# First full version of a pre-norm GNN layer in hand-synchronised Bass: edge messages, sorted segment sum through a pair table, and a pipelined node phase with variable extra windows

A Trainium2 kernel in raw Bass, reviewed for correctness before it was run.

## The reference

~~~python
import numpy as np
import jax
import jax.numpy as jnp
def _softmax(x, axis=-1):
    return jax.nn.softmax(x, axis=axis)
def _gelu(x):
    return jax.nn.gelu(x, approximate=True)
def _silu(x):
    return jax.nn.silu(x)
def _sigmoid(x):
    return jax.nn.sigmoid(x)
def _layernorm(x, axis=-1, eps=1e-05):
    m = jnp.mean(x, axis=axis, keepdims=True)
    v = jnp.var(x, axis=axis, keepdims=True)
    return (x - m) / jnp.sqrt(v + eps)
def _scatter_add(tgt, idx, src, axis=0):
    return tgt.at[idx].add(src)
def _segment_sum(src, seg, n):
    return jax.ops.segment_sum(src, seg, n)
kernel_name = 'mk_gnn_preln_d1_gnn_r64_f679d0'
def setup_inputs(seed: int=0):
    np.random.seed(seed)
    _w = jnp.asarray
    def _rec_inputs():
        import jax
        import jax.numpy as jnp
        _gk = jax.random.key(seed)
        x = -0.0003713 + 1 * jax.random.normal(jax.random.fold_in(_gk, 1), (100000, 128), jnp.float32)
        src = jax.random.randint(jax.random.fold_in(_gk, 2), (50000,), 0, 100000, jnp.int32)
        dst = jnp.minimum((100000 * jax.random.uniform(jax.random.fold_in(_gk, 3), (50000,)) ** 2.0).astype(jnp.int32), 99999)
        _o = jnp.argsort(dst, stable=True)
        src = src[_o]
        dst = dst[_o]
        edge_attr_16 = -5.3897e-05 + 0.999841 * jax.random.normal(jax.random.fold_in(_gk, 12), (50000, 16), jnp.float32)
        edge_type_2 = jax.random.randint(jax.random.fold_in(_gk, 13), (50000,), 0, 2, jnp.int32)
        return (x, src, dst, edge_attr_16, edge_type_2)
    x, src, dst, edge_attr_16, edge_type_2 = _rec_inputs()
    def _L0_gnn_setup():
        import jax, jax.numpy as jnp
        import numpy as np
        N = 100000
        E = 25000
        IN_DIM = 128
        EDGE_DIM = 16
        HID = 128
        MSG_IN = IN_DIM + EDGE_DIM + 2
        LN_EPS = 1e-05
        def _layernorm(x, gamma, beta):
            mu = jnp.mean(x, axis=-1, keepdims=True)
            var = jnp.mean(jnp.square(x - mu), axis=-1, keepdims=True)
            return (x - mu) * jax.lax.rsqrt(var + LN_EPS) * gamma + beta
        key = jax.random.key(seed)
        ks = jax.random.split(key, 16)
        s = 1.0 / np.sqrt(MSG_IN)
        s2 = 1.0 / np.sqrt(HID)
        s3 = 1.0 / np.sqrt(IN_DIM)
        return {'h': jax.random.normal(ks[0], (N, IN_DIM), dtype=jnp.float32), 'e_feat': jax.random.normal(ks[1], (E, EDGE_DIM), dtype=jnp.float32), 'src': jax.random.randint(ks[2], (E,), 0, N, dtype=jnp.int32), 'dst': jax.random.randint(ks[3], (E,), 0, N, dtype=jnp.int32), 'e_type': jax.random.randint(ks[4], (E,), 0, 2, dtype=jnp.int32), 'W1': jax.random.uniform(ks[5], (MSG_IN, HID), jnp.float32, -s, s), 'b1': jax.random.uniform(ks[6], (HID,), jnp.float32, -s, s), 'W2': jax.random.uniform(ks[7], (HID, HID), jnp.float32, -s2, s2), 'b2': jax.random.uniform(ks[8], (HID,), jnp.float32, -s2, s2), 'Ws': jax.random.uniform(ks[9], (IN_DIM, HID), jnp.float32, -s3, s3), 'bs': jax.random.uniform(ks[10], (HID,), jnp.float32, -s3, s3), 'gamma': jnp.ones((HID,), jnp.float32), 'beta': jnp.zeros((HID,), jnp.float32)}
    _L0_gnn_all = _L0_gnn_setup()
    _L0_gnn_in = {k: v for k, v in _L0_gnn_all.items() if k in ('W1', 'b1', 'W2', 'b2', 'Ws', 'bs', 'gamma', 'beta')}
    del _L0_gnn_all
    return {'x': x, 'src': src, 'dst': dst, 'edge_attr_16': edge_attr_16, 'edge_type_2': edge_type_2, 'L0_gnn_W1': _L0_gnn_in['W1'], 'L0_gnn_b1': _L0_gnn_in['b1'], 'L0_gnn_W2': _L0_gnn_in['W2'], 'L0_gnn_b2': _L0_gnn_in['b2'], 'L0_gnn_Ws': _L0_gnn_in['Ws'], 'L0_gnn_bs': _L0_gnn_in['bs'], 'L0_gnn_gamma': _L0_gnn_in['gamma'], 'L0_gnn_beta': _L0_gnn_in['beta']}
def reference(x, src, dst, edge_attr_16, edge_type_2, L0_gnn_W1, L0_gnn_b1, L0_gnn_W2, L0_gnn_b2, L0_gnn_Ws, L0_gnn_bs, L0_gnn_gamma, L0_gnn_beta):
    import jax
    import jax.numpy as jnp
    def _L0_gnn_ref(h, e_feat, src, dst, e_type, W1, b1, W2, b2, Ws, bs, gamma, beta):
        import jax, jax.numpy as jnp
        import numpy as np
        N = 100000
        E = 25000
        IN_DIM = 128
        EDGE_DIM = 16
        HID = 128
        MSG_IN = IN_DIM + EDGE_DIM + 2
        LN_EPS = 1e-05
        def _layernorm(x, gamma, beta):
            mu = jnp.mean(x, axis=-1, keepdims=True)
            var = jnp.mean(jnp.square(x - mu), axis=-1, keepdims=True)
            return (x - mu) * jax.lax.rsqrt(var + LN_EPS) * gamma + beta
        onehot = jax.nn.one_hot(e_type, 2, dtype=jnp.float32)
        z = jnp.concatenate([h[src], e_feat, onehot], axis=-1)
        m = jax.nn.relu(z @ W1 + b1) @ W2 + b2
        m_sum = jax.ops.segment_sum(m, dst, num_segments=N)
        out = h @ Ws + bs + m_sum
        out = jax.nn.relu(out)
        return _layernorm(out, gamma, beta)
    h = jnp.maximum(_layernorm(x, axis=-1), 0.0)
    x = x + _L0_gnn_ref(h, edge_attr_16, src, dst, edge_type_2, L0_gnn_W1, L0_gnn_b1, L0_gnn_W2, L0_gnn_b2, L0_gnn_Ws, L0_gnn_bs, L0_gnn_gamma, L0_gnn_beta)
    return x
_drawn_inputs = setup_inputs
def setup_inputs(seed=0):
    import zlib
    import numpy as np
    out = dict(_drawn_inputs(seed))
    spreads = {'L0_gnn_gamma': (1.0, 0.2), 'L0_gnn_beta': (0.0, 0.1)}
    factors = {}
    for name, (base, spread) in spreads.items():
        noise = np.random.default_rng([zlib.crc32(name.encode()), seed]).standard_normal(out[name].shape)
        drawn = base * np.exp(spread * noise) if base else spread * noise
        out[name] = jnp.asarray(drawn.astype(out[name].dtype))
    for name, factor in factors.items():
        out[name] = (out[name] * factor).astype(out[name].dtype)
    return out
~~~

## The kernel

A first version; none has passed the check yet.

The kernel runs the layer in two phases on five hand-synchronised engines. The edge phase gathers node rows, normalises them, runs the two-layer message MLP and stores the messages with their destinations in DRAM in edge order. A histogram built from one-hot matmuls gives every pair of 128-node tiles the start of its message range and a count of extra double windows. The node phase loads those windows, forms 0/1 selection matrices and accumulates bias, self term and messages in PSUM, then applies ReLU, the layer norm and the residual, with steps interleaved so that engines work on neighbouring blocks.

~~~python
from contextlib import ExitStack
import numpy as np
import concourse.bass as bass
from concourse import mybir
P = 128
D = 128
N = 100000
E = 50000
EF = 16
TYPES = 2
G = 4
BLK = G * P
EB = -(-E // BLK)
ET = EB * G
EP = EB * BLK
NB = -(-N // BLK)
NP = NB * BLK
PAIR = 2 * P
PAIRS = NP // PAIR
ROW = D + 4
DST = D
QL = 32
QH = -(-PAIRS // QL)
PAIR_BITS, QL_BITS = 8, 5
EPS = 1e-5
U = 8
R = 4
PEEL = 1
C_ID = 0
C_SLOT = C_ID + P
C_BASE = C_SLOT + PAIR
C_QL = C_BASE + PAIRS
C_TRI = C_QL + QL
C_ROWS = C_TRI + P
C_TYPE = C_ROWS + P
C_EPS = C_TYPE + 1
C_END = C_EPS + 1
assert 1 << PAIR_BITS == PAIR and 1 << QL_BITS == QL and QH <= P
class Step:
    def __init__(self, turn, slot):
        self.turn, self.slot = turn, slot
    @property
    def n(self):
        return self.turn * U + self.slot
    def back(self, k):
        return Step(self.turn + (self.slot - k) // U, (self.slot - k) % U)
    def use(self, ring):
        return self.turn * (U // ring) + self.slot // ring
    def exists(self, total):
        return not isinstance(self.turn, int) or 0 <= self.n < total
def run_blocks(eng, total, lag, step):
    turns = total // U
    for n in range(PEEL * U):
        step(Step(n // U, n % U))
    with eng.Fori(PEEL, turns) as turn:
        for slot in range(U):
            step(Step(turn, slot))
    for n in range(turns * U, total + lag):
        step(Step(n // U, n % U))
def build(nc, x, src, dst, dst_next, type_rows, ef_rows, w1, b1, w2, b2, ws, bs, gamma, beta, consts, out):
    f32, bf16, i32 = mybir.dt.float32, mybir.dt.bfloat16, mybir.dt.int32
    ALU, ACT = mybir.AluOpType, mybir.ActivationFunctionType
    AX = mybir.AxisListType
    messages = nc.dram_tensor("messages", (EP + 2 * P, ROW), f32, kind="Internal").ap()
    msg_store = messages[0:EP, :].rearrange("(p b g) r -> b p g r", p=P, g=G)
    x_rows = x.rearrange("(b q p k) d -> b p q (k d)", q=2, p=P, k=2)
    out_rows = out.rearrange("(b q p k) d -> b p q (k d)", q=2, p=P, k=2)
    ctx = ExitStack()
    with ctx:
        def sb(name, shape, dt=f32):
            return ctx.enter_context(nc.sbuf_tensor(name, shape, dt))
        def pb(name, shape, dt=f32):
            return ctx.enter_context(nc.psum_tensor(name, shape, dt))
        def sem(name):
            return ctx.enter_context(nc.semaphore(name))
        cst = sb("cst", [P, C_END])
        ident = cst[:, C_ID:C_ID + P]
        slot_of = cst[:, C_SLOT:C_SLOT + PAIR]
        tri = cst[:, C_TRI:C_TRI + P]
        w1_x = sb("w1_x", [D, D])
        w1_e = sb("w1_e", [TYPES + EF, D])
        w2_sb = sb("w2_sb", [D, D])
        ws_sb = sb("ws_sb", [D, D])
        b1_col = sb("b1_col", [D, 1])
        b2_bc = sb("b2_bc", [P, D])
        bs_bc = sb("bs_bc", [P, BLK])
        gamma_bc = sb("gamma_bc", [P, D])
        beta_bc = sb("beta_bc", [P, D])
        pick_rows = sb("pick_rows", [P, P], bf16)
        bs_parts = sb("bs_parts", [P, BLK], bf16)
        bs_hi = sb("bs_hi", [P, BLK], bf16)
        bs_rest = sb("bs_rest", [P, BLK])
        src_sb = sb("src_sb", [P, ET], i32)
        dst_sb = sb("dst_sb", [P, ET], i32)
        next_sb = sb("next_sb", [P, ET], i32)
        dst_f = sb("dst_f", [P, ET])
        next_f = sb("next_f", [P, ET])
        q_int = sb("q_int", [P, 2, ET], i32)
        q_f = sb("q_f", [P, 2, ET])
        hot_h = sb("hot_h", [P, ET, QH], bf16)
        hot_l = sb("hot_l", [P, ET, QL], bf16)
        falls = sb("falls", [P, 2])
        ones = sb("ones", [P, P])
        count = sb("count", [QH, QL])
        upto = sb("upto", [QH, QL])
        total = sb("total", [QH, 2])
        offset = sb("offset", [QH, 2])
        is_sorted = sb("is_sorted", [QH, 2])
        tab_f = sb("tab_f", [QH, QL, 2])
        tab_i = sb("tab_i", [QH, QL, 2], i32)
        table = sb("table", [1, QH * QL * 2], i32)
        pad_rows = sb("pad_rows", [P, 2, ROW])
        xg = sb("xg", [P, U, G, D])
        idx = sb("idx", [P, U, G], i32)
        ty = sb("ty", [TYPES, R, BLK], i32)
        ez = sb("ez", [TYPES + EF, R, BLK])
        msg = sb("msg", [P, R, G, ROW])
        stats = sb("stats", [P, G, 6])
        moments = sb("moments", [P, 2, G, 2])
        std = sb("std", [P, 2, G])
        rstd = sb("rstd", [P, G])
        xn = sb("xn", [P, 2, G, D])
        hT = sb("hT", [D, 2, BLK])
        tT = sb("tT", [D, 2, BLK])
        xb = sb("xb", [P, U, G, D])
        win = sb("win", [P, R, 2, ROW])
        sel = sb("sel", [P, 2, 2, PAIR])
        win_x = sb("win_x", [P, 4, 2, ROW])
        sel_x = sb("sel_x", [P, 4, 2, PAIR])
        r = sb("r", [P, R, G, D])
        stats2 = sb("stats2", [P, G, 6])
        moments2 = sb("moments2", [P, 2, G, 2])
        std2 = sb("std2", [P, 2, G])
        rstd2 = sb("rstd2", [P, G])
        y = sb("y", [P, R, G, D])
        ps_t = [pb(f"ps_t{i}", [D, BLK]) for i in range(2)]
        ps_z = [pb(f"ps_z{i}", [D, BLK]) for i in range(2)]
        ps_m = [pb(f"ps_m{i}", [P, BLK]) for i in range(2)]
        ps_q = pb("ps_q", [QH, BLK])
        s_idx = sem("src_loaded")
        s_lists = sem("dst_loaded")
        s_cst = sem("consts_loaded")
        s_w = sem("weights_loaded")
        s_gather = [sem(f"gathered{i}") for i in range(U)]
        s_ez = [sem(f"edge_feats_loaded{i}") for i in range(R)]
        s_ty = [sem(f"types_loaded{i}") for i in range(R)]
        s_mst = [sem(f"messages_stored{i}") for i in range(R)]
        s_pad = sem("pad_rows_stored")
        s_tab = sem("table_ready")
        s_x = [sem(f"x_loaded{i}") for i in range(U)]
        s_win = [sem(f"windows_loaded{i}") for i in range(R)]
        s_winx = [sem(f"extra_windows_loaded{i}") for i in range(4)]
        s_out = [sem(f"out_stored{i}") for i in range(R)]
        s_set = sem("setup_chain")
        s_fill = sem("fills_done")
        s_bias = sem("bias_parts_ready")
        s_hot = sem("one_hots_ready")
        s_hist = sem("histogram_ready")
        s_tot = sem("totals_ready")
        s_off = sem("offsets_ready")
        s_tabi = sem("table_computed")
        e_idx = sem("edge_indices")
        e_stats = sem("edge_stats")
        e_mom = sem("edge_moments")
        e_std = sem("edge_std")
        e_rstd = sem("edge_rstd")
        e_norm = sem("edge_normed")
        e_type = sem("edge_types_hot")
        e_tr = sem("edge_transposed")
        e_h = sem("edge_hT")
        e_z = sem("edge_z")
        e_t = sem("edge_tT")
        e_m = sem("edge_m")
        e_msg = sem("edge_msg")
        n_stats = sem("node_stats")
        n_mom = sem("node_moments")
        n_std = sem("node_std")
        n_rstd = sem("node_rstd")
        n_norm = sem("node_normed")
        n_tr = sem("node_transposed")
        n_h = sem("node_hT")
        n_sel = sem("node_sel")
        n_xb = sem("node_x_beta")
        n_u = sem("node_u")
        n_r = sem("node_r")
        n_stats2 = sem("node_stats2")
        n_mom2 = sem("node_moments2")
        n_std2 = sem("node_std2")
        n_rstd2 = sem("node_rstd2")
        n_cen = sem("node_centred")
        n_y = sem("node_y")
        x_sel = [sem(f"extra_sel{i}") for i in range(4)]
        x_used = [sem(f"extra_used{i}") for i in range(4)]
        def extra_slot(s, q):
            return 2 * (s.slot % 2) + q
        def load_table(eng, s):
            row = table[0:1, bass.ds(s.n * 4, 4)]
            _, v = nc.values_load_multi_w_load_instructions(
                row, engines=[eng.engine], min_val=0, max_val=EP,
                skip_runtime_bounds_check_because="the table's entries are at most EP by its construction")
            return v
        block = ctx.enter_context(nc.Block())
        @block.sync
        def _(sp):
            sp.dma_start(src_sb[:, :], src).then_inc(s_idx, 16)
            sp.dma_start(dst_sb[:, :], dst).then_inc(s_lists, 16)
            sp.dma_start(next_sb[:, :], dst_next).then_inc(s_lists, 16)
            sp.dma_start(cst[:, :], consts).then_inc(s_cst, 16)
            sp.dma_start(w1_x[:, :], w1[0:D, :]).then_inc(s_w, 16)
            sp.dma_start(w1_e[0:TYPES, :], w1[D + EF:D + EF + TYPES, :]).then_inc(s_w, 16)
            sp.dma_start(w1_e[TYPES:TYPES + EF, :], w1[D:D + EF, :]).then_inc(s_w, 16)
            sp.dma_start(w2_sb[:, :], w2).then_inc(s_w, 16)
            sp.dma_start(b1_col[:, :], b1).then_inc(s_w, 16)
            sp.dma_start(b2_bc[:, :], b2.partition_broadcast(P)).then_inc(s_w, 16)
            sp.dma_start(ws_sb[:, :], ws).then_inc(s_w, 16)
            sp.dma_start(bs_bc[:, :], bs.partition_broadcast(P)).then_inc(s_w, 16)
            sp.dma_start(gamma_bc[:, :], gamma.partition_broadcast(P)).then_inc(s_w, 16)
            sp.dma_start(beta_bc[:, :], beta.partition_broadcast(P)).then_inc(s_w, 16)
            def edge_step(s):
                if s.exists(EB):
                    if s.back(R).exists(EB):
                        sp.wait_ge(e_z, s.back(R).n + 1)
                    sp.dma_start(ty[:, s.slot % R, :], type_rows[bass.ds(s.n, 1), :, :].rearrange("a t e -> (a t) e"))\
                      .then_inc(s_ty[s.slot % R], 16)
                    sp.dma_start(ez[TYPES:, s.slot % R, :], ef_rows[bass.ds(s.n, 1), :, :].rearrange("a t e -> (a t) e"))\
                      .then_inc(s_ez[s.slot % R], 16)
                m = s.back(3)
                if m.exists(EB):
                    sp.wait_ge(e_msg, m.n + 1)
                    sp.dma_start(msg_store[bass.ds(m.n, 1), :, :, :].rearrange("a p g r -> (a p) g r"),
                                 msg[:, m.slot % R, :, :]).then_inc(s_mst[m.slot % R], 16)
            run_blocks(sp, EB, 3, edge_step)
            sp.wait_ge(s_fill, 1)
            sp.dma_start(messages[EP:EP + 2 * P, :].rearrange("(p k) r -> p k r", k=2), pad_rows[:, :, :])\
              .then_inc(s_pad, 16)
            sp.wait_ge(s_tabi, 1)
            sp.dma_start(table[:, :].rearrange("o (a b) -> o a b", a=QH), tab_i[:, :, :].rearrange("a b c -> a (b c)"))\
              .then_inc(s_tab, 16)
            sp.wait_ge(s_tab, 16)
            sp.wait_ge(s_pad, 16)
            for i in range(R):
                sp.wait_ge(s_mst[i], 16 * len(range(i, EB, R)))
            doubles = [sp.alloc_register(f"sp_doubles{i}") for i in range(4)]
            for reg in doubles:
                sp.reg_mov(reg, 0)
            def node_step(s):
                if s.exists(NB):
                    free = s.back(U)
                    if free.exists(NB):
                        sp.wait_ge(n_y, free.n + 1)
                    sp.dma_start(xb[:, s.slot, :, :].rearrange("p (q k) d -> p q (k d)", q=2),
                                 x_rows[bass.ds(s.n, 1), :, :, :].rearrange("a p q f -> (a p) q f")).then_inc(s_x[s.slot], 16)
                    v = load_table(sp, s)
                    if s.back(R).exists(NB):
                        sp.wait_ge(n_u, s.back(R).n + 1)
                    for q in range(2):
                        sp.dma_start(win[:, s.slot % R, q, :], messages[bass.ds(v[2 * q], P), :])\
                          .then_inc(s_win[s.slot % R], 16)
                    for q in range(2):
                        es = extra_slot(s, q)
                        with sp.If(v[2 * q + 1] > 0):
                            with sp.Fori(0, v[2 * q + 1]) as c:
                                sp.wait_ge(x_used[es], sp.snap(doubles[es]))
                                first = nc.s_assert_within(
                                    v[2 * q] + P + c * (2 * P), 0, EP,
                                    skip_runtime_bounds_check_because="windows past the first start before EP")
                                sp.dma_start(win_x[:, es, :, :],
                                             messages[bass.ds(first, 2 * P), :]
                                             .rearrange("(k p) r -> p k r", k=2)).then_inc(s_winx[es], 16)
                                sp.reg_add(doubles[es], doubles[es], 1)
                o = s.back(6)
                if o.exists(NB):
                    sp.wait_ge(n_y, o.n + 1)
                    sp.dma_start(out_rows[bass.ds(o.n, 1), :, :, :].rearrange("a p q f -> (a p) q f"),
                                 y[:, o.slot % R, :, :].rearrange("p (q k) d -> p q (k d)", q=2)).then_inc(s_out[o.slot % R], 16)
            run_blocks(sp, NB, 6, node_step)
            for i in range(R):
                sp.wait_ge(s_out[i], 16 * len(range(i, NB, R)))
        @block.gpsimd
        def _(pool):
            nc.gpsimd.memset(pad_rows[:, :, :], -1.0).then_inc(s_fill, 1)
            pool.wait_ge(s_idx, 16)
            def edge_step(s):
                free = s.back(U)
                if free.exists(EB):
                    pool.wait_ge(e_norm, free.n + 1)
                nc.gpsimd.tensor_copy(idx[:, s.slot, :], src_sb[:, bass.ds(s.n * G, G)]).then_inc(e_idx, 1)
                pool.wait_ge(s_idx, 16)
                pool.wait_ge(e_idx, s.n + 1)
                for g in range(G):
                    pool.indirect_dma_start(
                        out=xg[:, s.slot, g, :], out_offset=None, in_=x,
                        in_offset=bass.IndirectOffsetOnAxis(ap=idx[:, s.slot, g:g + 1], axis=0),
                    ).then_inc(s_gather[s.slot], 16)
            run_blocks(pool, EB, 0, edge_step)
            pool.wait_ge(s_w, 160)
            def node_step(s):
                pool.wait_ge(n_norm, s.n + 1)
                nc.gpsimd.tensor_tensor(xb[:, s.slot, :, :], xb[:, s.slot, :, :],
                                        beta_bc[:, :].unsqueeze(1).to_broadcast([P, G, D]), ALU.add).then_inc(n_xb, 1)
            run_blocks(pool, NB, 0, node_step)
        @block.scalar
        def _(act):
            act.wait_ge(s_w, 160)
            act.wait_ge(s_cst, 16)
            def standard_deviation(to, of):
                return nc.scalar.activation(to, of, ACT.Sqrt, bias=cst[:, C_EPS:C_EPS + 1])
            def edge_step(s):
                if s.exists(EB):
                    act.wait_ge(e_mom, s.n + 1)
                    standard_deviation(std[:, s.slot % 2, :], moments[:, s.slot % 2, :, 1]).then_inc(e_std, 1)
                h = s.back(1)
                if h.exists(EB):
                    act.wait_ge(e_tr, h.n + 1)
                    if h.back(2).exists(EB):
                        act.wait_ge(e_z, h.back(2).n + 1)
                    nc.scalar.activation(hT[:, h.slot % 2, :], ps_t[h.slot % 2][:, :], ACT.Relu).then_inc(e_h, 1)
                z = s.back(2)
                if z.exists(EB):
                    act.wait_ge(e_z, z.n + 1)
                    if z.back(2).exists(EB):
                        act.wait_ge(e_m, z.back(2).n + 1)
                    nc.scalar.activation(tT[:, z.slot % 2, :], ps_z[z.slot % 2][:, :], ACT.Relu, bias=b1_col[:, 0:1])\
                      .then_inc(e_t, 1)
            run_blocks(act, EB, 2, edge_step)
            def node_step(s):
                if s.exists(NB):
                    act.wait_ge(n_mom, s.n + 1)
                    standard_deviation(std[:, s.slot % 2, :], moments[:, s.slot % 2, :, 1]).then_inc(n_std, 1)
                h = s.back(1)
                if h.exists(NB):
                    act.wait_ge(n_tr, h.n + 1)
                    if h.back(2).exists(NB):
                        act.wait_ge(n_u, h.back(2).n + 1)
                    else:
                        act.wait_ge(e_z, EB)
                    nc.scalar.activation(hT[:, h.slot % 2, :], ps_t[h.slot % 2][:, :], ACT.Relu).then_inc(n_h, 1)
                f = s.back(3)
                if f.exists(NB):
                    act.wait_ge(n_mom2, f.n + 1)
                    standard_deviation(std2[:, f.slot % 2, :], moments2[:, f.slot % 2, :, 1]).then_inc(n_std2, 1)
                u = s.back(2)
                if u.exists(NB):
                    act.wait_ge(n_u, u.n + 1)
                    if u.back(R).exists(NB):
                        act.wait_ge(n_y, u.back(R).n + 1)
                    nc.scalar.activation(r[:, u.slot % R, :, :].rearrange("p g d -> p (g d)"), ps_m[u.slot % 2][:, :],
                                         ACT.Relu).then_inc(n_r, 1)
            run_blocks(act, NB, 3, node_step)
        @block.vector
        def _(dve):
            chain = [0]
            def link(ins):
                chain[0] += 1
                ins.then_inc(s_set, 1)
                dve.wait_ge(s_set, chain[0])
            nc.vector.memset(msg[:, :, :, :], 0.0)
            link(nc.vector.memset(ones[:, :], 1.0))
            dve.wait_ge(s_w, 160)
            dve.wait_ge(s_cst, 16)
            nc.vector.tensor_copy(pick_rows[:, :], cst[:, C_ROWS:C_ROWS + P])
            link(nc.vector.tensor_copy(bs_hi[:, :], bs_bc[:, :]))
            nc.vector.tensor_copy(bs_parts[0:32, :], bs_hi[0:32, :])
            link(nc.vector.tensor_tensor(bs_rest[:, :], bs_bc[:, :], bs_hi[:, :], ALU.subtract))
            link(nc.vector.tensor_copy(bs_hi[:, :], bs_rest[:, :]))
            nc.vector.tensor_copy(bs_parts[32:64, :], bs_hi[32:64, :])
            link(nc.vector.tensor_tensor(bs_rest[:, :], bs_rest[:, :], bs_hi[:, :], ALU.subtract))
            nc.vector.tensor_copy(bs_parts[64:96, :], bs_rest[64:96, :])
            nc.vector.tensor_copy(bs_parts[96:128, :], bs_rest[96:128, :]).then_inc(s_bias, 1)
            dve.wait_ge(s_lists, 32)
            nc.vector.tensor_scalar(q_int[:, 0, :], dst_sb[:, :], PAIR_BITS + QL_BITS, None, ALU.arith_shift_right)
            nc.vector.tensor_scalar(q_int[:, 1, :], dst_sb[:, :], PAIR_BITS, QL - 1, ALU.arith_shift_right,
                                    ALU.bitwise_and)
            nc.vector.tensor_copy(dst_f[:, :], dst_sb[:, :])
            link(nc.vector.tensor_copy(next_f[:, :], next_sb[:, :]))
            nc.vector.tensor_copy(q_f[:, :, :], q_int[:, :, :])
            link(nc.vector.tensor_tensor(next_f[:, :], next_f[:, :], dst_f[:, :], ALU.is_lt))
            nc.vector.tensor_reduce(falls[:, 0:1], next_f[:, :], axis=AX.X, op=ALU.add)
            nc.vector.tensor_reduce(falls[:, 1:2], next_f[:, :], axis=AX.X, op=ALU.add)
            for hot, k, n in ((hot_h, 0, QH), (hot_l, 1, QL)):
                last = nc.vector.tensor_tensor(hot[:, :, :], q_f[:, k, :].unsqueeze(2).to_broadcast([P, ET, n]),
                                               cst[:, C_QL:C_QL + n].unsqueeze(1).to_broadcast([P, ET, n]), ALU.is_equal)
            last.then_inc(s_hot, 1)
            def edge_step(s):
                if s.exists(EB):
                    dve.wait_ge(s_gather[s.slot], (s.turn + 1) * (16 * G))
                    for g in range(G):
                        last = nc.vector.bn_stats(stats[:, g, :], xg[:, s.slot, g, :])
                    last.then_inc(e_stats, 1)
                n = s.back(1)
                if n.exists(EB):
                    dve.wait_ge(e_std, n.n + 1)
                    nc.vector.reciprocal(rstd[:, :], std[:, n.slot % 2, :]).then_inc(e_rstd, 1)
                if s.exists(EB):
                    dve.wait_ge(s_cst, 16)
                    dve.wait_ge(e_stats, s.n + 1)
                    for g in range(G):
                        last = nc.vector.bn_aggr(moments[:, s.slot % 2, g, :], stats[:, g, :])
                    last.then_inc(e_mom, 1)
                if n.exists(EB):
                    if n.back(2).exists(EB):
                        dve.wait_ge(e_tr, n.back(2).n + 1)
                    dve.wait_ge(e_rstd, n.n + 1)
                    for g in range(G):
                        last = nc.vector.tensor_scalar(xn[:, n.slot % 2, g, :], xg[:, n.slot, g, :],
                                                       moments[:, n.slot % 2, g, 0:1], rstd[:, g:g + 1],
                                                       ALU.subtract, ALU.mult)
                    last.then_inc(e_norm, 1)
                    dve.wait_ge(s_ty[n.slot % R], (n.use(R) + 1) * 16)
                    if n.back(R).exists(EB):
                        dve.wait_ge(e_z, n.back(R).n + 1)
                    nc.vector.tensor_scalar(ez[0:TYPES, n.slot % R, :], ty[:, n.slot % R, :], type_id[:, 0:1], None,
                                            ALU.is_equal).then_inc(e_type, 1)
                m = s.back(4)
                if m.exists(EB):
                    dve.wait_ge(e_m, m.n + 1)
                    if m.back(R).exists(EB):
                        dve.wait_ge(s_mst[m.slot % R], m.use(R) * 16)
                    nc.vector.tensor_copy(msg[:, m.slot % R, :, DST], dst_f[:, bass.ds(m.n * G, G)])
                    nc.vector.tensor_tensor(msg[:, m.slot % R, :, 0:D],
                                            ps_m[m.slot % 2][:, :].rearrange("p (g d) -> p g d", g=G),
                                            b2_bc[:, :].unsqueeze(1).to_broadcast([P, G, D]), ALU.add).then_inc(e_msg, 1)
            type_id = cst[0:TYPES, C_TYPE:C_TYPE + 1]
            run_blocks(dve, EB, 4, edge_step)
            dve.wait_ge(s_hist, 1)
            nc.vector.tensor_copy(count[:, :], ps_q[:, 0:QL])
            link(nc.vector.tensor_scalar(is_sorted[:, :], ps_q[:, QL:QL + 2], 1.0, None, ALU.is_equal))
            link(nc.vector.tensor_tensor_scan(upto[:, :], ones[0:QH, 0:QL], count[:, :], 0.0, ALU.mult, ALU.add))
            nc.vector.tensor_copy(total[:, :], upto[:, QL - 1:QL].to_broadcast([QH, 2])).then_inc(s_tot, 1)
            dve.wait_ge(s_off, 1)
            link(nc.vector.tensor_copy(offset[:, :], ps_q[:, QL + 2:QL + 4]))
            link(nc.vector.tensor_tensor(upto[:, :], upto[:, :], count[:, :], ALU.subtract))
            nc.vector.tensor_scalar(tab_f[:, :, 0], upto[:, :], offset[:, 0:1], is_sorted[:, 0:1], ALU.add, ALU.mult)
            link(nc.vector.tensor_scalar(total[:, :], is_sorted[:, :], -float(EP), float(EP), ALU.mult, ALU.add))
            link(nc.vector.tensor_scalar(tab_f[:, :, 1], count[:, :], total[:, 0:1], float(P - 1), ALU.max, ALU.add))
            link(nc.vector.tensor_copy(tab_i[:, :, :], tab_f[:, :, :]))
            nc.vector.tensor_scalar(tab_i[:, :, 1], tab_i[:, :, 1], 8, None, ALU.arith_shift_right).then_inc(s_tabi, 1)
            dve.wait_ge(s_tab, 16)
            doubles = [dve.alloc_register(f"dve_doubles{i}") for i in range(4)]
            for reg in doubles:
                dve.reg_mov(reg, 0)
            def select(s, q, to, window):
                return nc.vector.tensor_scalar(to, slot_of, window[:, DST:DST + 1],
                                               cst[:, bass.ds(s.n * 2 + C_BASE + q, 1)], ALU.subtract, ALU.is_equal)
            def node_step(s):
                if s.exists(NB):
                    dve.wait_ge(s_x[s.slot], (s.turn + 1) * 16)
                    for g in range(G):
                        last = nc.vector.bn_stats(stats[:, g, :], xb[:, s.slot, g, :])
                    last.then_inc(n_stats, 1)
                n = s.back(1)
                if n.exists(NB):
                    dve.wait_ge(n_std, n.n + 1)
                    nc.vector.reciprocal(rstd[:, :], std[:, n.slot % 2, :]).then_inc(n_rstd, 1)
                if s.exists(NB):
                    dve.wait_ge(s_cst, 16)
                    dve.wait_ge(n_stats, s.n + 1)
                    for g in range(G):
                        last = nc.vector.bn_aggr(moments[:, s.slot % 2, g, :], stats[:, g, :])
                    last.then_inc(n_mom, 1)
                if n.exists(NB):
                    if n.back(2).exists(NB):
                        dve.wait_ge(n_tr, n.back(2).n + 1)
                    else:
                        dve.wait_ge(e_tr, EB)
                    dve.wait_ge(n_rstd, n.n + 1)
                    for g in range(G):
                        last = nc.vector.tensor_scalar(xn[:, n.slot % 2, g, :], xb[:, n.slot, g, :],
                                                       moments[:, n.slot % 2, g, 0:1], rstd[:, g:g + 1],
                                                       ALU.subtract, ALU.mult)
                    last.then_inc(n_norm, 1)
                f = s.back(3)
                if f.exists(NB):
                    dve.wait_ge(n_r, f.n + 1)
                    for g in range(G):
                        last = nc.vector.bn_stats(stats2[:, g, :], r[:, f.slot % R, g, :])
                    last.then_inc(n_stats2, 1)
                if n.exists(NB):
                    v = load_table(dve, n)
                    dve.wait_ge(s_win[n.slot % R], (n.use(R) + 1) * 32)
                    if n.back(2).exists(NB):
                        dve.wait_ge(n_u, n.back(2).n + 1)
                    for q in range(2):
                        last = select(n, q, sel[:, n.slot % 2, q, :], win[:, n.slot % R, q, :])
                    last.then_inc(n_sel, 1)
                    for q in range(2):
                        es = extra_slot(n, q)
                        with dve.If(v[2 * q + 1] > 0):
                            with dve.Fori(0, v[2 * q + 1]):
                                done = dve.snap(doubles[es])
                                dve.wait_ge(s_winx[es], (done + 1) * 16)
                                dve.wait_ge(x_used[es], done)
                                for w in range(2):
                                    last = select(n, q, sel_x[:, es, w, :], win_x[:, es, w, :])
                                last.then_inc(x_sel[es], 1)
                                dve.reg_add(doubles[es], doubles[es], 1)
                if f.exists(NB):
                    dve.wait_ge(s_cst, 16)
                    dve.wait_ge(n_stats2, f.n + 1)
                    for g in range(G):
                        last = nc.vector.bn_aggr(moments2[:, f.slot % 2, g, :], stats2[:, g, :])
                    last.then_inc(n_mom2, 1)
                o = s.back(4)
                if o.exists(NB):
                    dve.wait_ge(n_std2, o.n + 1)
                    nc.vector.reciprocal(rstd2[:, :], std2[:, o.slot % 2, :]).then_inc(n_rstd2, 1)
                    for g in range(G):
                        last = nc.vector.scalar_tensor_tensor(r[:, o.slot % R, g, :], r[:, o.slot % R, g, :],
                                                              moments2[:, o.slot % 2, g, 0:1], gamma_bc[:, :],
                                                              ALU.subtract, ALU.mult)
                    last.then_inc(n_cen, 1)
                    dve.wait_ge(n_xb, o.n + 1)
                    if o.back(R).exists(NB):
                        dve.wait_ge(s_out[o.slot % R], o.use(R) * 16)
                    dve.wait_ge(n_rstd2, o.n + 1)
                    dve.wait_ge(n_cen, o.n + 1)
                    for g in range(G):
                        last = nc.vector.scalar_tensor_tensor(y[:, o.slot % R, g, :], r[:, o.slot % R, g, :],
                                                              rstd2[:, g:g + 1], xb[:, o.slot, g, :], ALU.mult, ALU.add)
                    last.then_inc(n_y, 1)
            run_blocks(dve, NB, 4, node_step)
        @block.tensor
        def _(pe):
            pe.wait_ge(s_hot, 1)
            HU = 4
            hist = ps_q[:, 0:QL]
            for t in range(HU):
                nc.tensor.matmul(hist, hot_h[:, t, :], hot_l[:, t, :], start=(t == 0), stop=False)
            with pe.Fori(1, ET // HU - 1) as i:
                for t in range(HU):
                    nc.tensor.matmul(hist, hot_h[:, bass.ds(i * HU + t, 1), :].rearrange("p a b -> p (a b)"),
                                     hot_l[:, bass.ds(i * HU + t, 1), :].rearrange("p a b -> p (a b)"),
                                     start=False, stop=False)
            for t in range(ET - HU, ET):
                nc.tensor.matmul(hist, hot_h[:, t, :], hot_l[:, t, :], start=False, stop=(t == ET - 1))
            nc.tensor.matmul(ps_q[:, QL:QL + 2], ones[:, 0:QH], falls[:, :], start=True, stop=True).then_inc(s_hist, 1)
            pe.wait_ge(s_w, 160)
            pe.wait_ge(s_cst, 16)
            def edge_step(s):
                if s.exists(EB):
                    pe.wait_ge(e_norm, s.n + 1)
                    if s.back(2).exists(EB):
                        pe.wait_ge(e_h, s.back(2).n + 1)
                    for g in range(G):
                        last = nc.tensor.transpose(ps_t[s.slot % 2][:, g * P:(g + 1) * P], xn[:, s.slot % 2, g, :], ident)
                    last.then_inc(e_tr, 1)
                z = s.back(1)
                if z.exists(EB):
                    pe.wait_ge(e_type, z.n + 1)
                    pe.wait_ge(s_ez[z.slot % R], (z.use(R) + 1) * 16)
                    if z.back(2).exists(EB):
                        pe.wait_ge(e_t, z.back(2).n + 1)
                    nc.tensor.matmul(ps_z[z.slot % 2][:, :], w1_e[:, :], ez[:, z.slot % R, :], start=True, stop=False)
                    pe.wait_ge(e_h, z.n + 1)
                    nc.tensor.matmul(ps_z[z.slot % 2][:, :], w1_x[:, :], hT[:, z.slot % 2, :], start=False, stop=True)\
                      .then_inc(e_z, 1)
                m = s.back(2)
                if m.exists(EB):
                    pe.wait_ge(e_t, m.n + 1)
                    if m.back(2).exists(EB):
                        pe.wait_ge(e_msg, m.back(2).n + 1)
                    for g in range(G):
                        last = nc.tensor.matmul(ps_m[m.slot % 2][:, g * D:(g + 1) * D],
                                                tT[:, m.slot % 2, g * P:(g + 1) * P], w2_sb[:, :], start=True, stop=True)
                    last.then_inc(e_m, 1)
            run_blocks(pe, EB, 2, edge_step)
            pe.wait_ge(s_tot, 1)
            nc.tensor.matmul(ps_q[:, QL + 2:QL + 4], tri[0:QH, 0:QH], total[:, :], start=True, stop=True).then_inc(s_off, 1)
            pe.wait_ge(s_bias, 1)
            pe.wait_ge(s_tab, 16)
            doubles = [pe.alloc_register(f"pe_doubles{i}") for i in range(4)]
            for reg in doubles:
                pe.reg_mov(reg, 0)
            def node_step(s):
                if s.exists(NB):
                    pe.wait_ge(n_norm, s.n + 1)
                    if s.back(2).exists(NB):
                        pe.wait_ge(n_h, s.back(2).n + 1)
                    else:
                        pe.wait_ge(e_h, EB)
                    for g in range(G):
                        last = nc.tensor.transpose(ps_t[s.slot % 2][:, g * P:(g + 1) * P], xn[:, s.slot % 2, g, :], ident)
                    last.then_inc(n_tr, 1)
                u = s.back(1)
                if u.exists(NB):
                    v = load_table(pe, u)
                    ps_u = ps_m[u.slot % 2]
                    if u.back(2).exists(NB):
                        pe.wait_ge(n_r, u.back(2).n + 1)
                    else:
                        pe.wait_ge(e_msg, EB)
                    nc.tensor.matmul(ps_u[:, :], pick_rows[:, :], bs_parts[:, :], start=True, stop=False)
                    pe.wait_ge(n_h, u.n + 1)
                    for g in range(G):
                        nc.tensor.matmul(ps_u[:, g * D:(g + 1) * D], hT[:, u.slot % 2, g * P:(g + 1) * P], ws_sb[:, :],
                                         start=False, stop=False)
                    for q in range(2):
                        es = extra_slot(u, q)
                        with pe.If(v[2 * q + 1] > 0):
                            with pe.Fori(0, v[2 * q + 1]) as c:
                                pe.wait_ge(x_sel[es], pe.snap(doubles[es]) + 1)
                                for w in range(2):
                                    for k in range(2):
                                        g = 2 * q + k
                                        last = nc.tensor.matmul(ps_u[:, g * D:(g + 1) * D],
                                                                sel_x[:, es, w, k * P:(k + 1) * P], win_x[:, es, w, 0:D],
                                                                start=False, stop=False)
                                last.then_inc(x_used[es], 1)
                                pe.reg_add(doubles[es], doubles[es], 1)
                    pe.wait_ge(n_sel, u.n + 1)
                    for q in range(2):
                        for k in range(2):
                            g = 2 * q + k
                            last = nc.tensor.matmul(ps_u[:, g * D:(g + 1) * D], sel[:, u.slot % 2, q, k * P:(k + 1) * P],
                                                    win[:, u.slot % R, q, 0:D], start=False, stop=(g == G - 1))
                    last.then_inc(n_u, 1)
            run_blocks(pe, NB, 1, node_step)
def kernel(x, src, dst, edge_attr_16, edge_type_2, L0_gnn_W1, L0_gnn_b1, L0_gnn_W2, L0_gnn_b2, L0_gnn_Ws, L0_gnn_bs,
           L0_gnn_gamma, L0_gnn_beta):
    import concourse.bacc as bacc
    from concourse.bass_utils import run_bass_kernel_spmd
    def padded(a, rows, fill=0):
        a = np.asarray(a)
        whole = np.full((rows,) + a.shape[1:], fill, a.dtype)
        whole[:len(a)] = a
        return whole
    dst_all = padded(dst, EP + 1, -1)
    types = padded(edge_type_2, EP).reshape(P, EB, G).transpose(1, 2, 0).reshape(EB, 1, BLK)
    feats = padded(edge_attr_16, EP).reshape(P, EB, G, EF).transpose(1, 3, 2, 0).reshape(EB, EF, BLK)
    consts = np.zeros((P, C_END), np.float32)
    consts[:, C_ID:C_ID + P] = np.eye(P)
    consts[:, C_SLOT:C_SLOT + PAIR] = np.arange(PAIR).reshape(P, 2).T.reshape(1, PAIR)
    consts[:, C_BASE:C_BASE + PAIRS] = -np.arange(0, NP, PAIR)
    consts[:, C_QL:C_QL + QL] = np.arange(QL)
    consts[:, C_TRI:C_TRI + P] = np.triu(np.ones((P, P)), 1)
    consts[[0, 32, 64], C_ROWS:C_ROWS + P] = 1.0
    consts[:, C_TYPE] = np.arange(P)
    consts[:, C_EPS] = EPS
    arrays = {
        "x": padded(x, NP), "src": padded(src, EP).reshape(P, ET), "dst": dst_all[:EP].reshape(P, ET),
        "dst_next": dst_all[1:].reshape(P, ET), "types": np.repeat(types, TYPES, axis=1), "feats": feats,
        "w1": L0_gnn_W1, "b1": np.asarray(L0_gnn_b1).reshape(D, 1), "w2": L0_gnn_W2, "b2": L0_gnn_b2, "ws": L0_gnn_Ws,
        "bs": np.tile(np.asarray(L0_gnn_bs), G), "gamma": L0_gnn_gamma, "beta": L0_gnn_beta, "consts": consts,
    }
    arrays = {f"in_{k}": np.ascontiguousarray(a) for k, a in arrays.items()}
    nc = bacc.Bacc("TRN2", target_bir_lowering=False, num_devices=1)
    args = [nc.dram_tensor(k, a.shape, mybir.dt.from_np(a.dtype), kind="ExternalInput").ap() for k, a in arrays.items()]
    out = nc.dram_tensor("out", (NP, D), mybir.dt.float32, kind="ExternalOutput").ap()
    build(nc, *args, out)
    result = run_bass_kernel_spmd(nc, [arrays], core_ids=[0])
    return result.results[0]["out"][:N]
~~~

## The check

The check is the build for the chip, then a run in the instruction-level simulator with its race detector on. The run must end, and the outputs must be finite and agree with the reference within bounds. The ways it can end:

A. it passes
B. a data race: two accesses to the same memory (SBUF, PSUM or DRAM) that nothing orders, a PSUM bank conflict among them
C. a semaphore race: a wait that different increments can meet, or an increment or clear that is not ordered with a wait and can change what the wait sees
D. deadlock or hang: instructions wait on each other for ever, whether the build finds the cycle, the simulator stops, or the run times out
E. NaN or inf turns up in an output or on the way
F. wrong values: finite, but they differ from the reference by more than the check allows
G. a read of memory that was never written or still holds another tile's data, or an access out of bounds
H. the build refuses the kernel: no space, an operand or instruction that the hardware rules do not allow, or a check of the builder such as low-precision accumulation
I. the chip stops the program with an error

## The review, before the run

**Least trust: the extra-window loops in the node phase.**

Block 0 covers pairs 0 and 1. `dst` is `100000 * u**2`, so the share below 256 is sqrt(0.00256) = 0.0506, about 2530 edges. The table entry is (2530 + 127) >> 8 = 10 doubles for q=0, all on `es` = 0.

SP, `node_step(0)`:
- It loads `xb` for block 0 and both windows, then enters `sp.Fori(0, v[2 * q + 1])`.
- Trip 0 waits for `x_used[0]` >= 0 and issues its DMA. Trip 1 runs `sp.wait_ge(x_used[es], sp.snap(doubles[es]))` with the value 1.
- Only PE raises `x_used`. SP cannot reach `node_step(1)`, which loads `x` for block 1, before that.

DVE:
- Block 0 is normalised and its extras selected in step 1, because `n = s.back(1)`.
- Step 1 opens with `dve.wait_ge(s_x[s.slot], (s.turn + 1) * 16)` for block 1, a load SP has not issued.

PE:
- Step 0 opens with `pe.wait_ge(n_norm, s.n + 1)`. DVE raises that only in step 1.

The ring is SP on `x_used[0]`, PE on `n_norm`, DVE on `s_x[1]`, back to SP. No other engine raises any of the three.

A second ring stands even if `x` were prefetched. In step 1 DVE's second trip waits on `dve.wait_ge(x_used[es], done)` with `done` = 1. PE consumes block 0's extras in its step 1 (`u = s.back(1)`), after waiting for `n_norm` >= 2. DVE raises that in step 2. Any pair before the last block with two or more doubles (more than 384 edges) closes both rings. A single double does not, because SP issues `xb` before its wait.

**Edge phase order.** DVE step s needs `e_std` of s-1, `e_tr` of s-3 and `e_m` of s-4. PE produces the last in step s-2, which needs `e_norm` of s-2 from DVE step s-1. SP issues `ty` and `ez` for s before it waits for `e_msg` of s-3. No cycle there.

**Counts, safe.**
- `s_w` has ten DMAs for 160; `s_lists` two for 32.
- `s_gather` rises by 64 a use and `s_win` by 32.
- `use(R)` equals n // 4, so the `s_mst` and `s_out` waits match.
- The tails reach `total + lag` on each engine. 92 semaphores are used.

**Reuse, safe.**
- `xg` is held by `e_norm` eight back, `xn` by `e_tr`, `hT` by `e_z`, `tT` by `e_m`.
- `ps_t` is held by `e_h`, `ps_z` by `e_t`, `ps_m` by `e_msg`.
- The first node blocks wait for the `EB` totals.
- `stats` and `rstd` are overwritten by the same in-order DVE without a wait. Only a strict same-engine WAR rule would object. Read-after-write pairs on DVE do wait.

**Space.** SBUF is about 173 KiB per partition; PSUM is seven banks.

**PSUM groups.** The bias matmul opens the whole `ps_u` bank with `start=True` and later slices accumulate. In `ps_q` later starts clear written bits, not the finished histogram's data, as the Trainium skill's PSUM page states.

**Indices and numerics, safe.**
- `slot_of` holds 2p + k, matching `(b q p k)`.
- Padding destinations of -1 match no slot.
- One fall means sorted. The triangular matmul gives the exclusive prefix.
- The last window stays within `EP + 2 * P` rows.
- The bias is split into three bf16 parts and loses nothing that matters.

**Build doubts.** The table DMA pairs shape [1, 13, 64] with [13, 64]. `select` uses a dynamic column as pointer scalar. PE, DVE and SP nest runtime loops. A refusal at one of these would come before the hang.

Chances: A 0.03, B 0.06, C 0.04, D 0.71, E 0.01, F 0.02, G 0.02, H 0.10, I 0.01.

Forecast: D.

## The result

The version failed with a data race.

~~~text
RaceCondition: Single-core race (core 0)
WRITE(stats) without proper synchronization with prior op READ(stats) which is DVE instruction #26, but this WRITE is only synchronized with DVE instructions through #25.
Prior Instruction I-2857 : DVE BNStatsAggregate wait:S[edge_stats]>=1 out=[dt.float32@moments_set:[[16, 128], [1, 2]]] in=[dt.float32@stats_set:[[24, 128], [1, 6]]] 
Current Instruction I-2862 : DVE BNStats wait:S[gathered1]>=64 out=[dt.float32@stats_set:[[24, 128], [1, 6]]] in=[dt.float32@xg_set+512:[[4096, 128], [1, 128]]] 
~~~

## The repair

A later version passed the same check. Against the failing version:

~~~diff
--- before.py
+++ after.py
@@ -115,10 +115,10 @@
         ty = sb("ty", [TYPES, R, BLK], i32)
         ez = sb("ez", [TYPES + EF, R, BLK])
         msg = sb("msg", [P, R, G, ROW])
-        stats = sb("stats", [P, G, 6])
-        moments = sb("moments", [P, 2, G, 2])
-        std = sb("std", [P, 2, G])
-        rstd = sb("rstd", [P, G])
+        stats = sb("stats", [P, 2, G, 6])
+        moments = sb("moments", [P, R, G, 2])
+        std = sb("std", [P, R, G])
+        rstd = sb("rstd", [P, 2, G])
         xn = sb("xn", [P, 2, G, D])
         hT = sb("hT", [D, 2, BLK])
         tT = sb("tT", [D, 2, BLK])
@@ -128,10 +128,10 @@
         win_x = sb("win_x", [P, 4, 2, ROW])
         sel_x = sb("sel_x", [P, 4, 2, PAIR])
         r = sb("r", [P, R, G, D])
-        stats2 = sb("stats2", [P, G, 6])
-        moments2 = sb("moments2", [P, 2, G, 2])
-        std2 = sb("std2", [P, 2, G])
-        rstd2 = sb("rstd2", [P, G])
+        stats2 = sb("stats2", [P, 2, G, 6])
+        moments2 = sb("moments2", [P, R, G, 2])
+        std2 = sb("std2", [P, R, G])
+        rstd2 = sb("rstd2", [P, 2, G])
         y = sb("y", [P, R, G, D])
         ps_t = [pb(f"ps_t{i}", [D, BLK]) for i in range(2)]
         ps_z = [pb(f"ps_z{i}", [D, BLK]) for i in range(2)]
@@ -152,6 +152,7 @@
         s_winx = [sem(f"extra_windows_loaded{i}") for i in range(4)]
         s_out = [sem(f"out_stored{i}") for i in range(R)]
         s_set = sem("setup_chain")
+        s_passed = sem("waits_passed")
         s_fill = sem("fills_done")
         s_bias = sem("bias_parts_ready")
         s_hot = sem("one_hots_ready")
@@ -193,6 +194,9 @@
         x_used = [sem(f"extra_used{i}") for i in range(4)]
         def extra_slot(s, q):
             return 2 * (s.slot % 2) + q
+        def wait_ahead(eng, semaphore, value):
+            eng.wait_ge(semaphore, value)
+            eng.sem_inc(s_passed, 1)
         def load_table(eng, s):
             row = table[0:1, bass.ds(s.n * 4, 4)]
             _, v = nc.values_load_multi_w_load_instructions(
@@ -256,8 +260,11 @@
                     for q in range(2):
                         sp.dma_start(win[:, s.slot % R, q, :], messages[bass.ds(v[2 * q], P), :])\
                           .then_inc(s_win[s.slot % R], 16)
+                e = s.back(3)
+                if e.exists(NB):
+                    v = load_table(sp, e)
                     for q in range(2):
-                        es = extra_slot(s, q)
+                        es = extra_slot(e, q)
                         with sp.If(v[2 * q + 1] > 0):
                             with sp.Fori(0, v[2 * q + 1]) as c:
                                 sp.wait_ge(x_used[es], sp.snap(doubles[es]))
@@ -285,8 +292,7 @@
                 if free.exists(EB):
                     pool.wait_ge(e_norm, free.n + 1)
                 nc.gpsimd.tensor_copy(idx[:, s.slot, :], src_sb[:, bass.ds(s.n * G, G)]).then_inc(e_idx, 1)
-                pool.wait_ge(s_idx, 16)
-                pool.wait_ge(e_idx, s.n + 1)
+                wait_ahead(pool, e_idx, s.n + 1)
                 for g in range(G):
                     pool.indirect_dma_start(
                         out=xg[:, s.slot, g, :], out_offset=None, in_=x,
@@ -308,7 +314,7 @@
             def edge_step(s):
                 if s.exists(EB):
                     act.wait_ge(e_mom, s.n + 1)
-                    standard_deviation(std[:, s.slot % 2, :], moments[:, s.slot % 2, :, 1]).then_inc(e_std, 1)
+                    standard_deviation(std[:, s.slot % R, :], moments[:, s.slot % R, :, 1]).then_inc(e_std, 1)
                 h = s.back(1)
                 if h.exists(EB):
                     act.wait_ge(e_tr, h.n + 1)
@@ -326,7 +332,7 @@
             def node_step(s):
                 if s.exists(NB):
                     act.wait_ge(n_mom, s.n + 1)
-                    standard_deviation(std[:, s.slot % 2, :], moments[:, s.slot % 2, :, 1]).then_inc(n_std, 1)
+                    standard_deviation(std[:, s.slot % R, :], moments[:, s.slot % R, :, 1]).then_inc(n_std, 1)
                 h = s.back(1)
                 if h.exists(NB):
                     act.wait_ge(n_tr, h.n + 1)
@@ -338,7 +344,7 @@
                 f = s.back(3)
                 if f.exists(NB):
                     act.wait_ge(n_mom2, f.n + 1)
-                    standard_deviation(std2[:, f.slot % 2, :], moments2[:, f.slot % 2, :, 1]).then_inc(n_std2, 1)
+                    standard_deviation(std2[:, f.slot % R, :], moments2[:, f.slot % R, :, 1]).then_inc(n_std2, 1)
                 u = s.back(2)
                 if u.exists(NB):
                     act.wait_ge(n_u, u.n + 1)
@@ -385,25 +391,24 @@
                 if s.exists(EB):
                     dve.wait_ge(s_gather[s.slot], (s.turn + 1) * (16 * G))
                     for g in range(G):
-                        last = nc.vector.bn_stats(stats[:, g, :], xg[:, s.slot, g, :])
+                        last = nc.vector.bn_stats(stats[:, s.slot % 2, g, :], xg[:, s.slot, g, :])
                     last.then_inc(e_stats, 1)
                 n = s.back(1)
                 if n.exists(EB):
+                    if n.back(2).exists(EB):
+                        dve.wait_ge(e_tr, n.back(2).n + 1)
                     dve.wait_ge(e_std, n.n + 1)
-                    nc.vector.reciprocal(rstd[:, :], std[:, n.slot % 2, :]).then_inc(e_rstd, 1)
+                    nc.vector.reciprocal(rstd[:, n.slot % 2, :], std[:, n.slot % R, :]).then_inc(e_rstd, 1)
                 if s.exists(EB):
-                    dve.wait_ge(s_cst, 16)
-                    dve.wait_ge(e_stats, s.n + 1)
-                    for g in range(G):
-                        last = nc.vector.bn_aggr(moments[:, s.slot % 2, g, :], stats[:, g, :])
+                    wait_ahead(dve, e_stats, s.n + 1)
+                    for g in range(G):
+                        last = nc.vector.bn_aggr(moments[:, s.slot % R, g, :], stats[:, s.slot % 2, g, :])
                     last.then_inc(e_mom, 1)
                 if n.exists(EB):
-                    if n.back(2).exists(EB):
-                        dve.wait_ge(e_tr, n.back(2).n + 1)
                     dve.wait_ge(e_rstd, n.n + 1)
                     for g in range(G):
                         last = nc.vector.tensor_scalar(xn[:, n.slot % 2, g, :], xg[:, n.slot, g, :],
-                                                       moments[:, n.slot % 2, g, 0:1], rstd[:, g:g + 1],
+                                                       moments[:, n.slot % R, g, 0:1], rstd[:, n.slot % 2, g:g + 1],
                                                        ALU.subtract, ALU.mult)
                     last.then_inc(e_norm, 1)
                     dve.wait_ge(s_ty[n.slot % R], (n.use(R) + 1) * 16)
@@ -446,67 +451,68 @@
                 if s.exists(NB):
                     dve.wait_ge(s_x[s.slot], (s.turn + 1) * 16)
                     for g in range(G):
-                        last = nc.vector.bn_stats(stats[:, g, :], xb[:, s.slot, g, :])
+                        last = nc.vector.bn_stats(stats[:, s.slot % 2, g, :], xb[:, s.slot, g, :])
                     last.then_inc(n_stats, 1)
                 n = s.back(1)
-                if n.exists(NB):
-                    dve.wait_ge(n_std, n.n + 1)
-                    nc.vector.reciprocal(rstd[:, :], std[:, n.slot % 2, :]).then_inc(n_rstd, 1)
-                if s.exists(NB):
-                    dve.wait_ge(s_cst, 16)
-                    dve.wait_ge(n_stats, s.n + 1)
-                    for g in range(G):
-                        last = nc.vector.bn_aggr(moments[:, s.slot % 2, g, :], stats[:, g, :])
-                    last.then_inc(n_mom, 1)
                 if n.exists(NB):
                     if n.back(2).exists(NB):
                         dve.wait_ge(n_tr, n.back(2).n + 1)
                     else:
                         dve.wait_ge(e_tr, EB)
+                    dve.wait_ge(n_std, n.n + 1)
+                    nc.vector.reciprocal(rstd[:, n.slot % 2, :], std[:, n.slot % R, :]).then_inc(n_rstd, 1)
+                if s.exists(NB):
+                    wait_ahead(dve, n_stats, s.n + 1)
+                    for g in range(G):
+                        last = nc.vector.bn_aggr(moments[:, s.slot % R, g, :], stats[:, s.slot % 2, g, :])
+                    last.then_inc(n_mom, 1)
+                if n.exists(NB):
                     dve.wait_ge(n_rstd, n.n + 1)
                     for g in range(G):
                         last = nc.vector.tensor_scalar(xn[:, n.slot % 2, g, :], xb[:, n.slot, g, :],
-                                                       moments[:, n.slot % 2, g, 0:1], rstd[:, g:g + 1],
+                                                       moments[:, n.slot % R, g, 0:1], rstd[:, n.slot % 2, g:g + 1],
                                                        ALU.subtract, ALU.mult)
                     last.then_inc(n_norm, 1)
                 f = s.back(3)
                 if f.exists(NB):
                     dve.wait_ge(n_r, f.n + 1)
                     for g in range(G):
-                        last = nc.vector.bn_stats(stats2[:, g, :], r[:, f.slot % R, g, :])
+                        last = nc.vector.bn_stats(stats2[:, f.slot % 2, g, :], r[:, f.slot % R, g, :])
                     last.then_inc(n_stats2, 1)
-                if n.exists(NB):
-                    v = load_table(dve, n)
-                    dve.wait_ge(s_win[n.slot % R], (n.use(R) + 1) * 32)
-                    if n.back(2).exists(NB):
-                        dve.wait_ge(n_u, n.back(2).n + 1)
+                w = s.back(2)
+                if w.exists(NB):
+                    v = load_table(dve, w)
+                    dve.wait_ge(s_win[w.slot % R], (w.use(R) + 1) * 32)
+                    if w.back(2).exists(NB):
+                        dve.wait_ge(n_u, w.back(2).n + 1)
                     for q in range(2):
-                        last = select(n, q, sel[:, n.slot % 2, q, :], win[:, n.slot % R, q, :])
+                        last = select(w, q, sel[:, w.slot % 2, q, :], win[:, w.slot % R, q, :])
                     last.then_inc(n_sel, 1)
                     for q in range(2):
-                        es = extra_slot(n, q)
+                        es = extra_slot(w, q)
                         with dve.If(v[2 * q + 1] > 0):
                             with dve.Fori(0, v[2 * q + 1]):
                                 done = dve.snap(doubles[es])
                                 dve.wait_ge(s_winx[es], (done + 1) * 16)
                                 dve.wait_ge(x_used[es], done)
-                                for w in range(2):
-                                    last = select(n, q, sel_x[:, es, w, :], win_x[:, es, w, :])
+                                for i in range(2):
+                                    last = select(w, q, sel_x[:, es, i, :], win_x[:, es, i, :])
                                 last.then_inc(x_sel[es], 1)
                                 dve.reg_add(doubles[es], doubles[es], 1)
                 if f.exists(NB):
-                    dve.wait_ge(s_cst, 16)
-                    dve.wait_ge(n_stats2, f.n + 1)
-                    for g in range(G):
-                        last = nc.vector.bn_aggr(moments2[:, f.slot % 2, g, :], stats2[:, g, :])
+                    wait_ahead(dve, n_stats2, f.n + 1)
+                    for g in range(G):
+                        last = nc.vector.bn_aggr(moments2[:, f.slot % R, g, :], stats2[:, f.slot % 2, g, :])
                     last.then_inc(n_mom2, 1)
                 o = s.back(4)
                 if o.exists(NB):
+                    if o.back(2).exists(NB):
+                        dve.wait_ge(n_y, o.back(2).n + 1)
                     dve.wait_ge(n_std2, o.n + 1)
-                    nc.vector.reciprocal(rstd2[:, :], std2[:, o.slot % 2, :]).then_inc(n_rstd2, 1)
+                    nc.vector.reciprocal(rstd2[:, o.slot % 2, :], std2[:, o.slot % R, :]).then_inc(n_rstd2, 1)
                     for g in range(G):
                         last = nc.vector.scalar_tensor_tensor(r[:, o.slot % R, g, :], r[:, o.slot % R, g, :],
-                                                              moments2[:, o.slot % 2, g, 0:1], gamma_bc[:, :],
+                                                              moments2[:, o.slot % R, g, 0:1], gamma_bc[:, :],
                                                               ALU.subtract, ALU.mult)
                     last.then_inc(n_cen, 1)
                     dve.wait_ge(n_xb, o.n + 1)
@@ -516,7 +522,7 @@
                     dve.wait_ge(n_cen, o.n + 1)
                     for g in range(G):
                         last = nc.vector.scalar_tensor_tensor(y[:, o.slot % R, g, :], r[:, o.slot % R, g, :],
-                                                              rstd2[:, g:g + 1], xb[:, o.slot, g, :], ALU.mult, ALU.add)
+                                                              rstd2[:, o.slot % 2, g:g + 1], xb[:, o.slot, g, :], ALU.mult, ALU.add)
                     last.then_inc(n_y, 1)
             run_blocks(dve, NB, 4, node_step)
         @block.tensor
~~~

## Which parts matter

Each of these was run through the same check:

- only the part of the repair at lines 118 to 155 (from `stats = sb("stats", [P, G, 6])`) of the failing version: was refused by the build ("AssertionError: bn_stats output free size must be 6, got 24 /   line 351, in build: @block.vector /   line 425, in _: run_blocks(dve, EB, 4, edge_step)")
- only the part of the repair at lines 311 to 388 (from `standard_deviation(std[:, s.slot % 2, :], moments[:, s.slot % 2, :, 1]`) of the failing version: was refused by the build ("IndexError: index 2 for dimension 1 is out of range [0, 2) for [128, 2, 4]. Note bass does not support negative indexing. /   line 302, in build: @block.scalar /   line 325, in _: run_blocks(act, EB, 2, edge_step)")
- the repair without its part at lines 311 to 388 (from `standard_deviation(std[:, s.slot % 2, :], moments[:, s.slot % 2, :, 1]`) of the failing version: was refused by the build ("AssertionError: bn_stats output free size must be 6, got 24 /   line 356, in build: @block.vector /   line 429, in _: run_blocks(dve, EB, 4, edge_step)")
- the repair without its part at lines 392 to 460 (from `dve.wait_ge(e_std, n.n + 1)`) of the failing version: was refused by the build ("IndexError: index 2 for dimension 1 is out of range [0, 2) for [128, 2, 4, 6]. Note bass does not support negative indexing. /   line 356, in build: @block.vector /   line 430, in _: run_blocks(dve, EB, 4, edge_step)")
- the repair without its part at lines 466 to 487 (from `dve.wait_ge(n_rstd, n.n + 1)`) of the failing version: was refused by the build ("AssertionError: tensor_scalar scalar2 must be a scalar (free_size=1), got 4 /   line 356, in build: @block.vector /   line 518, in _: run_blocks(dve, NB, 4, node_step)")

## Why

**The fault.** `stats = sb("stats", [P, G, 6])` has a single slot. Each DVE edge step opens by writing it:

`last = nc.vector.bn_stats(stats[:, g, :], xg[:, s.slot, g, :])`

The `bn_aggr` loop of the previous step reads it, and no wait orders the earlier read before the later write.

**Counting the message out.**
- DVE setup issues 21 instructions: two memsets, nine bias instructions, eight from the lists up to the two reductions, and the two one-hots.
- `bn_stats` of step 0 is #22 to #25. `bn_aggr` of step 0 is #26 to #29.
- The prior instruction waits for `edge_stats` >= 1 and reads `stats` at offset 0. That is #26, step 0 with g = 0.
- The current instruction reads `xg_set+512`, which is slot 1 because `G * D` = 512. It waits for `gathered1` >= 64. That is step 1 with g = 0, writing the bytes #26 reads.

The last DVE completion that DVE had waited for was `dve.wait_ge(e_stats, s.n + 1)` in step 0, raised by #25. Hence "only synchronized with DVE instructions through #25".

Step 1 does contain a wait that would cover #26. `dve.wait_ge(e_std, n.n + 1)` follows ACT's wait on `e_mom`, which #29 raises. It stands after the `bn_stats` loop, one stage too late.

**What removes it.** `stats` becomes `[P, 2, G, 6]`, indexed by `s.slot % 2`. `bn_stats` of step s now overwrites what `bn_aggr` of step s-2 read. DVE passed the `e_std` wait for s-2 during step s-1, so the order goes through ACT. This is a real ordering, not a silenced check.

**The other widened tiles (by reading; not run alone).**
- `rstd` has the same gap in the edge phase: it had one slot, read by the normalising `tensor_scalar` and rewritten by the next `reciprocal`, which no wait orders after that read. It gets two slots, and the `e_tr` or `n_tr` wait for n-2 moves ahead of the `reciprocal`.
- `moments` had two slots. `bn_aggr` of step s rewrote what `tensor_scalar` had read in step s-1, but the `e_stats` or `n_stats` wait just before it is raised by `bn_stats` of step s, which follows that read on DVE, so it seems ordered already. It gets `R` slots all the same.
- `stats2` has the shape of `stats`, but a wait on `n_stats`, `n_rstd` or `n_rstd2`, raised after the earlier read, stands before each overwrite, so it seems ordered already. `rstd2` is covered in the same way by `n_stats`, `n_rstd` or `n_stats2` until the last drain step, where its `reciprocal` follows only a wait on `n_std2` that does not cover the last read. Its repair adds a wait on `n_y` for `o.back(2)`.
- `std`, `std2` and `moments2` seem ordered already by the `e_mom` or `n_mom`, `n_mom2` and `n_cen` waits. Their widening looks like uniformity.

**Unrelated to the message.** SP's extra windows move to `e = s.back(3)` and DVE's window selection to `w = s.back(2)`. They break a separate deadlock.
- In code order, SP's waiter is its second trip on `x_used[0]` in `node_step(0)`. Its holder is PE's extra loop in PE's `node_step(1)`.
- PE first waits in its `node_step(0)` for `n_norm` >= 1, which DVE raises in its `node_step(1)`.
- DVE opens that step waiting for block 1's `x`, which SP issues only in its own `node_step(1)`.

So SP waits for PE, PE for DVE and DVE for SP. The race stopped the run in the edge phase, so this hang is not run.

**What the runs decide.** Every partial repair shown was refused by the build, because the new shapes and the new indices must change together. The runs therefore isolate neither the extra slots, nor the moved waits, nor the moved windows. `wait_ahead` increments `s_passed`, on which nothing shown waits. Whether the pass needs it is not settled. One slot with a wait on `e_mom` before `bn_stats` might also do (not run).

## On a chip

Harm is doubtful: by the code three more `bn_aggr` instructions stand between the read and the overwrite on one DVE queue, and the Trainium skill's page "VectorE: DVE Perf Modes" describes a pipeline flush between DVE instructions, though an instruction that is not held may start earlier, and the stale data it measures between two instructions are for a read after a write. That page does not promise that an unsynchronised overwrite after a read is safe, and nothing shown tests it on a chip.

## The review in hindsight

The review found the place and dismissed it: "`stats` and `rstd` are overwritten by the same in-order DVE without a wait. Only a strict same-engine WAR rule would object." That was filed under "Reuse, safe", with 0.06 for a race. It assumed without checking that DVE program order satisfies a race detector for an overwrite after a read.

The code argued against that assumption. It waits on DVE's own semaphores between DVE instructions, as in `dve.wait_ge(e_stats, s.n + 1)`, so program order was already not counted as completion for reads after writes. The next question was which DVE instruction had last been waited for when `bn_stats` of step 1 runs. Counting from the top gives #25, while the reader of `stats` is #26.

The second slip was one of order. The forecast was for the first failure. The unwaited overwrite sits in edge step 1, and the deadlock lies in the node phase after 98 edge blocks. Even a moderate doubt about the overwrite should have weighed more than it did.

The two deadlock rings agree with the code, and the repair moves SP's and DVE's loops in them. No run reached them.

## What to carry to other kernels

In hand-synchronised code, treat an overwrite after a read on one engine as needing a wait: for each single-slot scratch tile, name the last completion the engine has waited for before the next write, and check that it covers the last reader. A wait that stands later in the same step does not count; a second slot can let the previous step's wait do the work, if that wait covers the reader of the slot being overwritten. When two faults are suspected, place them in time, because the earlier one decides how the check fails.
